# A change to a kernel

A Trainium2 kernel in raw Bass. Each change is traced through the code before it is run; then its result is given, and at the end why.

## The inputs

From the reference program:

~~~python
kernel_name = 'mk_dlrm_tower_d1_rec_r8_40e70d'
~~~

The reference program's inputs, by name, type and shape:

~~~text
r_bottom_output: float32 [512, 128]
ids: int32 [512, 26]
tbl_0: float32 [1000, 128]
tbl_1: float32 [125000, 128]
tbl_2: float32 [12500, 128]
tbl_3: float32 [1250, 128]
tbl_4: float32 [1000, 128]
tbl_5: float32 [1000, 128]
tbl_6: float32 [1250, 128]
tbl_7: float32 [1000, 128]
tbl_8: float32 [12500, 128]
tbl_9: float32 [1250, 128]
tbl_10: float32 [12500, 128]
tbl_11: float32 [12500, 128]
tbl_12: float32 [1250, 128]
tbl_13: float32 [1250, 128]
tbl_14: float32 [1250, 128]
tbl_15: float32 [1000, 128]
tbl_16: float32 [1000, 128]
tbl_17: float32 [1000, 128]
tbl_18: float32 [12500, 128]
tbl_19: float32 [12500, 128]
tbl_20: float32 [12500, 128]
tbl_21: float32 [1000, 128]
tbl_22: float32 [1000, 128]
tbl_23: float32 [1000, 128]
tbl_24: float32 [1000, 128]
tbl_25: float32 [1000, 128]
W_top1: float32 [479, 512]
b_top1: float32 [512]
W_top2: float32 [512, 256]
b_top2: float32 [256]
W_top3: float32 [256, 1]
~~~

## The kernel

This version passes the check below.

~~~python
from contextlib import ExitStack
import concourse.bass as bass
from concourse import mybir
F32 = mybir.dt.float32
F32R = mybir.dt.float32r
I32 = mybir.dt.int32
ALU = mybir.AluOpType
ACT = mybir.ActivationFunctionType
P = 128
BATCH = 512
TILES = BATCH // P
D = 128
TABLE_ROWS = [1000, 125000, 12500, 1250, 1000, 1000, 1250, 1000, 12500, 1250, 12500, 12500, 1250,
              1250, 1250, 1000, 1000, 1000, 12500, 12500, 12500, 1000, 1000, 1000, 1000, 1000]
TABLES = len(TABLE_ROWS)
FEATURES = TABLES + 1
HIDDEN1, HIDDEN2 = 512, 256
ROWS, CHUNKS = 1000, 8
SPREAD = ROWS // CHUNKS
ONE_HOT = [f for f in range(TABLES) if TABLE_ROWS[f] == ROWS][:8]
GATHERED = [f for f in range(TABLES) if f not in ONE_HOT]
POSITIONS = [0] + [f + 1 for f in ONE_HOT] + [f + 1 for f in GATHERED]
FIRST_GATHERED = 1 + len(ONE_HOT)
PER_FILL = 4
GROUPS = [range(i, min(i + PER_FILL, len(GATHERED))) for i in range(0, len(GATHERED), PER_FILL)]
CLASSES = 4
CLASS = P // CLASSES
Z_CHUNKS = -(-FEATURES // CLASSES)
FILL_BANKS = 3
W1_CHUNKS = Z_CHUNKS + 1
W1_PIECE = 2
W1_PIECES = W1_CHUNKS // W1_PIECE
BY_SCALAR = (CHUNKS - 1,)
HALF = P // 2
def order_of_work():
    g = [[("group", t, k) for k in range(len(GROUPS))] for t in range(TILES)]
    look_ups = [("one_hot", n) for n in range(len(ONE_HOT))]
    gram, layer1, turn, layer2, layer3 = ([(kind, t) for t in range(TILES)] for kind in STAGES)
    items = [("bottom",), look_ups[0]]
    early = g[0] + g[1][:-2]
    for n, look_up in enumerate(look_ups[1:]):
        items += [look_up] + early[n:n + 1]
    items += early[len(look_ups) - 1:]
    items += [gram[0]] + g[1][-2:] + [gram[1], layer1[0], g[2][0], turn[0], layer1[1], layer2[0], g[2][1], turn[1],
                                      layer3[0], g[2][2], layer2[1]] + g[2][3:]
    items += [gram[2], layer3[1]] + g[3][:-1] + [layer1[2], g[3][-1], gram[3], turn[2], layer2[2], layer3[2]]
    return items + [layer1[3], turn[3], layer2[3], layer3[3]]
STAGES = ("gram", "layer1", "turn", "layer2", "layer3")
WORK = order_of_work()
FILLS = [w for w in WORK if w[0] in ("bottom", "one_hot", "group", "turn")]
def emptied_by(n):
    return 1 if n < FILLS.index(("one_hot", len(ONE_HOT) - 1)) else n % 2
def fills_of(engine, before):
    return sum(emptied_by(n) == engine for n in range(before))
W1_AFTER = [FILLS.index(("one_hot", len(ONE_HOT) - 3)) + i for i in range(W1_PIECES)]
def looked_up(n):
    return FILLS.index(("one_hot", n)) + 1
def build(nc, bottom, ids, ids_by_table, tables, w1, w2, b2, w3, out):
    with ExitStack() as ctx:
        def sb(name, shape, dt=F32):
            return ctx.enter_context(nc.sbuf_tensor(name, shape, dt))
        def ps(name, shape):
            return ctx.enter_context(nc.psum_tensor(name, shape, F32))
        def sem(name):
            return ctx.enter_context(nc.semaphore(name))
        ids_sb = sb("ids_sb", [P, TILES, TABLES], I32)
        bottom_sb = sb("bottom_sb", [P, TILES, D])
        rows_sb = sb("rows_sb", [P, 2, len(GATHERED), D])
        feat = sb("feat", [P, BATCH, FEATURES])
        z = sb("z", [P, Z_CHUNKS, P])
        z_hi = sb("z_hi", [P, Z_CHUNKS, P], F32R)
        z_lo = sb("z_lo", [P, Z_CHUNKS, P], F32R)
        bottom_hi = sb("bottom_hi", [P, BATCH], F32R)
        bottom_lo = sb("bottom_lo", [P, BATCH], F32R)
        w1_sb = sb("w1_sb", [P, 2, W1_PIECE, HIDDEN1])
        w1_hi = sb("w1_hi", [P, W1_CHUNKS, HIDDEN1], F32R)
        w1_lo = sb("w1_lo", [P, W1_CHUNKS, HIDDEN1], F32R)
        w2_sb = sb("w2_sb", [P, HIDDEN1 // P, HIDDEN2])
        w3_sb = sb("w3_sb", [P, HIDDEN2 // P])
        b2_sb = sb("b2_sb", [P, HIDDEN2 // P])
        h1 = sb("h1", [P, HIDDEN1])
        h1_turned = sb("h1_turned", [P, HIDDEN1 // P, P])
        h2 = sb("h2", [P, HIDDEN2 // P, P])
        y_sb = sb("y_sb", [P, TILES])
        identity = sb("identity", [P, P])
        row_number_i = sb("row_number_i", [P, CHUNKS], I32)
        row_number = sb("row_number", [P, CHUNKS])
        minus_row = sb("minus_row", [P, CHUNKS])
        one = sb("one", [P, 1])
        distance = sb("distance", [P, BATCH])
        ids_bc = sb("ids_bc", [P, 2, BATCH], I32)
        table_sb = sb("table_sb", [P, 2, CHUNKS, D])
        table_hi = sb("table_hi", [P, 2, CHUNKS, D], F32R)
        table_lo = sb("table_lo", [P, 2, CHUNKS, D], F32R)
        one_hot = sb("one_hot", [P, 2, CHUNKS, BATCH], F32R)
        fill_ps = [ps(f"fill_ps{i}", [P, BATCH]) for i in range(FILL_BANKS)]
        gram_ps = ps("gram_ps", [P, CLASS, CLASS])
        h1_ps = [ps(f"h1_ps{i}", [P, HIDDEN1]) for i in range(2)]
        last_ps = ps("last_ps", [P, BATCH])
        h2_ps = [last_ps[:, mb * P:(mb + 1) * P] for mb in range(HIDDEN2 // P)]
        y_ps = last_ps[:, HIDDEN2:HIDDEN2 + TILES]
        ids_loaded = sem("ids_loaded")
        bottom_loaded = sem("bottom_loaded")
        table_loaded = [sem(f"table_loaded{i}") for i in range(2)]
        weights_loaded = sem("weights_loaded")
        w1_loaded = [sem(f"w1_loaded{i}") for i in range(2)]
        w1_hi_ready = sem("w1_hi_ready")
        w1_lo_ready = sem("w1_lo_ready")
        bottom_hi_ready = sem("bottom_hi_ready")
        bottom_lo_ready = sem("bottom_lo_ready")
        gathered = [[sem(f"gathered{t}_{k}") for k in range(len(GROUPS))] for t in range(TILES)]
        cleared = sem("cleared")
        identity_ready = sem("identity_ready")
        iota_ready = sem("iota_ready")
        one_ready = sem("one_ready")
        row_number_ready = sem("row_number_ready")
        minus_row_ready = sem("minus_row_ready")
        hi_ready = sem("hi_ready")
        lo_ready = sem("lo_ready")
        one_hot_ready = sem("one_hot_ready")
        one_hot_chunk_ready = sem("one_hot_chunk_ready")
        distance_ready = sem("distance_ready")
        z_preset = sem("z_preset")
        filled = sem("filled")
        emptied = [sem("emptied_by_vector"), sem("emptied_by_scalar")]
        gram_done = sem("gram_done")
        z_ready = [sem("z_ready_vector"), sem("z_ready_scalar")]
        z_hi_ready = sem("z_hi_ready")
        z_lo_ready = sem("z_lo_ready")
        layer1_done = sem("layer1_done")
        h1_ready = [sem("h1_ready_vector"), sem("h1_ready_scalar")]
        layer2_done = sem("layer2_done")
        h2_ready = [sem("h2_ready_vector"), sem("h2_ready_scalar")]
        layer3_done = sem("layer3_done")
        y_ready = sem("y_ready")
        stored = sem("stored")
        block = ctx.enter_context(nc.Block())
        @block.sync
        def _(sp):
            sp.dma_start(ids_sb[:], ids.rearrange("(p t) f -> p t f", t=TILES)).then_inc(ids_loaded, 16)
            def load_table(n):
                f = ONE_HOT[n]
                sp.dma_start(ids_bc[:, n % 2], ids_by_table[f:f + 1, :].to_broadcast([P, BATCH])).then_inc(table_loaded[n % 2], 16)
                src = tables[f].rearrange("(p c) d -> p c d", c=CHUNKS)
                most = SPREAD // 16 * 16
                sp.dma_start(table_sb[0:most, n % 2], src[0:most]).then_inc(table_loaded[n % 2], 16)
                sp.dma_start(table_sb[most:SPREAD, n % 2], src[most:SPREAD]).then_inc(table_loaded[n % 2], 16)
            def load_w1(i):
                sp.dma_start(w1_sb[:, i % 2], w1[:, i * W1_PIECE:(i + 1) * W1_PIECE]).then_inc(w1_loaded[i % 2], 16)
            load_table(0)
            sp.dma_start(bottom_sb[:], bottom.rearrange("(p t) d -> p t d", t=TILES)).then_inc(bottom_loaded, 16)
            load_table(1)
            load_w1(0)
            load_w1(1)
            for n in range(2, len(ONE_HOT)):
                sp.wait_ge(lo_ready, n - 1)
                sp.wait_ge(one_hot_chunk_ready, len(BY_SCALAR) * (n - 1))
                load_table(n)
            for i in range(2, W1_PIECES):
                sp.wait_ge(w1_lo_ready, i - 1)
                load_w1(i)
            sp.dma_start(w2_sb[:], w2.rearrange("(c p) m -> p c m", p=P)).then_inc(weights_loaded, 16)
            sp.dma_start(w3_sb[:], w3.rearrange("(p c) o -> p (c o)", p=P)).then_inc(weights_loaded, 16)
            sp.dma_start(b2_sb[:], b2.rearrange("(p c) -> p c", p=P)).then_inc(weights_loaded, 16)
            sp.wait_ge(y_ready, 1)
            sp.dma_start(out.rearrange("(p t) o -> p (t o)", t=TILES), y_sb[:]).then_inc(stored, 16)
            sp.wait_ge(stored, 16)
        @block.gpsimd
        def _(pool):
            pool.memset(identity[:], 0.0).then_inc(cleared, 1)
            pool.iota(row_number_i[:], pattern=[[1, CHUNKS]], base=0, channel_multiplier=CHUNKS).then_inc(iota_ready, 1)
            pool.wait_ge(cleared, 1)
            pool.affine_select(out=identity[:], in_=identity[:], compare_op=ALU.not_equal, fill=1.0, base=0,
                               pattern=[[-1, P]], channel_multiplier=1).then_inc(identity_ready, 1)
            pool.memset(one[:], 1.0).then_inc(one_ready, 1)
            pool.wait_ge(ids_loaded, 16)
            for t in range(TILES):
                for k, group in enumerate(GROUPS):
                    if t >= 2:
                        pool.wait_ge(filled, FILLS.index(("group", t - 2, k)) + 1)
                    for i in group:
                        f = GATHERED[i]
                        pool.indirect_dma_start(
                            rows_sb[:, t % 2, i, :], None, tables[f],
                            bass.IndirectOffsetOnAxis(ap=ids_sb[:, t, f:f + 1], axis=0),
                        ).then_inc(gathered[t][k], 16)
        def copy_on(engine):
            return nc.vector.tensor_copy if engine == 0 else nc.scalar.copy
        def empty_fill(eng, engine, n):
            bank = fill_ps[n % FILL_BANKS]
            eng.wait_ge(filled, n + 1)
            item = FILLS[n]
            if item[0] == "bottom":
                src = bank[:].rearrange("d (t p) -> d p t", t=TILES)
                dst = feat[:, :, 0].rearrange("d (p t) -> d p t", t=TILES)
                nc.scalar.copy(bottom_hi[:], bank[:]).then_inc(bottom_hi_ready, 1)
            elif item[0] == "one_hot":
                src, dst = bank[:], feat[:, :, 1 + item[1]]
            elif item[0] == "turn":
                src, dst = bank[:], h1_turned[:].rearrange("n b p -> n (b p)")
            else:
                _, t, k = item
                count, first = len(GROUPS[k]), FIRST_GATHERED + GROUPS[k][0]
                src = bank[:, 0:count * P].rearrange("d (i p) -> d p i", i=count)
                dst = feat[:, t::TILES, first:first + count]
            copy_on(engine)(dst, src).then_inc(emptied[engine], 1)
        def empty_gram(eng, engine, t):
            eng.wait_ge(gram_done, t + 1)
            if t >= 1:
                eng.wait_ge(z_hi_ready, t)
                eng.wait_ge(z_lo_ready, t)
            for j in range(CLASSES):
                if j // 2 != engine:
                    continue
                for c in range(CLASSES):
                    chunks = len(range(c, FEATURES, CLASSES))
                    src = gram_ps[CLASS * j:CLASS * j + FEATURES, :, c:FEATURES:CLASSES]
                    dst = z[CLASS * c:CLASS * c + FEATURES, 0:chunks, CLASS * j:CLASS * (j + 1)]
                    last = copy_on(engine)(dst, src.rearrange("f s g -> f g s"))
            last.then_inc(z_ready[engine], 1)
        @block.vector
        def _(dve):
            nc.vector.memset(z[:], 1.0).then_inc(z_preset, 1)
            dve.wait_ge(iota_ready, 1)
            nc.vector.tensor_copy(row_number[:], row_number_i[:]).then_inc(row_number_ready, 1)
            dve.wait_ge(row_number_ready, 1)
            def make_one_hot(n):
                dve.wait_ge(table_loaded[n % 2], 48 * (n // 2 + 1))
                if n >= 2:
                    dve.wait_ge(filled, looked_up(n - 2))
                for c in (c for c in range(CHUNKS) if c not in BY_SCALAR):
                    last = nc.vector.tensor_scalar(one_hot[0:SPREAD, n % 2, c], ids_bc[0:SPREAD, n % 2],
                                                   row_number[0:SPREAD, c:c + 1], None, ALU.is_equal)
                last.then_inc(one_hot_ready, 1)
                dve.wait_ge(hi_ready, n + 1)
                nc.vector.tensor_tensor(table_lo[0:SPREAD, n % 2], table_sb[0:SPREAD, n % 2],
                                        table_hi[0:SPREAD, n % 2].bitcast(F32), ALU.subtract).then_inc(lo_ready, 1)
            def split_w1(i):
                dve.wait_ge(w1_hi_ready, i + 1)
                nc.vector.tensor_tensor(w1_lo[:, i * W1_PIECE:(i + 1) * W1_PIECE], w1_sb[:, i % 2],
                                        w1_hi[:, i * W1_PIECE:(i + 1) * W1_PIECE].bitcast(F32),
                                        ALU.subtract).then_inc(w1_lo_ready, 1)
            make_one_hot(0)
            make_one_hot(1)
            for item in WORK:
                if item in FILLS:
                    n = FILLS.index(item)
                    if emptied_by(n) == 0:
                        empty_fill(dve, 0, n)
                    if item[0] == "bottom":
                        dve.wait_ge(emptied[1], 1)
                        nc.vector.tensor_tensor(bottom_lo[:].rearrange("d (t p) -> d t p", t=TILES),
                                                feat[:, :, 0].rearrange("d (p t) -> d t p", t=TILES),
                                                bottom_hi[:].bitcast(F32).rearrange("d (t p) -> d t p", t=TILES),
                                                ALU.subtract).then_inc(bottom_lo_ready, 1)
                    if item[0] == "one_hot" and item[1] + 2 < len(ONE_HOT):
                        make_one_hot(item[1] + 2)
                    if n in W1_AFTER:
                        split_w1(W1_AFTER.index(n))
                elif item[0] == "gram":
                    t = item[1]
                    if t == 0:
                        dve.wait_ge(z_preset, 1)
                    empty_gram(dve, 0, t)
                    dve.wait_ge(z_hi_ready, t + 1)
                    nc.vector.tensor_tensor(z_lo[:], z[:], z_hi[:].bitcast(F32), ALU.subtract).then_inc(z_lo_ready, 1)
                elif item[0] == "layer1":
                    t = item[1]
                    dve.wait_ge(layer1_done, t + 1)
                    nc.vector.tensor_scalar_max(h1[0:HALF], h1_ps[t % 2][0:HALF], 0.0).then_inc(h1_ready[0], 1)
                elif item[0] == "layer2":
                    dve.wait_ge(layer2_done, item[1] + 1)
                    for mb in range(HIDDEN2 // P):
                        last = nc.vector.tensor_scalar(h2[0:HALF, mb], h2_ps[mb][0:HALF], b2_sb[0:HALF, mb:mb + 1], 0.0,
                                                       ALU.add, ALU.max)
                    last.then_inc(h2_ready[0], 1)
            dve.wait_ge(layer3_done, 1)
            nc.vector.tensor_copy(y_sb[:], y_ps).then_inc(y_ready, 1)
        @block.scalar
        def _(act):
            def split_table(n):
                act.wait_ge(table_loaded[n % 2], 48 * (n // 2 + 1))
                if n >= 2:
                    act.wait_ge(filled, looked_up(n - 2))
                nc.scalar.copy(table_hi[0:SPREAD, n % 2], table_sb[0:SPREAD, n % 2]).then_inc(hi_ready, 1)
                for at, c in enumerate(BY_SCALAR):
                    done = n * len(BY_SCALAR) + at
                    if done:
                        act.wait_ge(one_hot_chunk_ready, done)
                    nc.scalar.activation(distance[0:SPREAD], ids_bc[0:SPREAD, n % 2], ACT.Abs,
                                         bias=minus_row[0:SPREAD, c:c + 1]).then_inc(distance_ready, 1)
                    act.wait_ge(distance_ready, done + 1)
                    nc.scalar.activation(one_hot[0:SPREAD, n % 2, c], distance[0:SPREAD], ACT.Relu,
                                         bias=one[0:SPREAD], scale=-1.0).then_inc(one_hot_chunk_ready, 1)
            def split_w1(i):
                act.wait_ge(w1_loaded[i % 2], 16 * (i // 2 + 1))
                nc.scalar.copy(w1_hi[:, i * W1_PIECE:(i + 1) * W1_PIECE], w1_sb[:, i % 2]).then_inc(w1_hi_ready, 1)
            act.wait_ge(row_number_ready, 1)
            nc.scalar.mul(minus_row[:], row_number[:], -1.0).then_inc(minus_row_ready, 1)
            act.wait_ge(minus_row_ready, 1)
            act.wait_ge(one_ready, 1)
            split_table(0)
            split_table(1)
            for item in WORK:
                if item in FILLS:
                    n = FILLS.index(item)
                    if emptied_by(n) == 1:
                        empty_fill(act, 1, n)
                    if item[0] == "one_hot" and item[1] + 2 < len(ONE_HOT):
                        split_table(item[1] + 2)
                    if n in W1_AFTER:
                        split_w1(W1_AFTER.index(n))
                elif item[0] == "gram":
                    t = item[1]
                    if t == 0:
                        act.wait_ge(z_preset, 1)
                    empty_gram(act, 1, t)
                    act.wait_ge(z_ready[0], t + 1)
                    act.wait_ge(z_ready[1], t + 1)
                    if t >= 1:
                        act.wait_ge(layer1_done, t)
                    nc.scalar.copy(z_hi[:], z[:]).then_inc(z_hi_ready, 1)
                elif item[0] == "layer1":
                    t = item[1]
                    act.wait_ge(layer1_done, t + 1)
                    nc.scalar.activation(h1[HALF:P], h1_ps[t % 2][HALF:P], ACT.Relu).then_inc(h1_ready[1], 1)
                elif item[0] == "layer2":
                    act.wait_ge(layer2_done, item[1] + 1)
                    for mb in range(HIDDEN2 // P):
                        last = nc.scalar.activation(h2[HALF:P, mb], h2_ps[mb][HALF:P], ACT.Relu, bias=b2_sb[HALF:P, mb:mb + 1])
                    last.then_inc(h2_ready[1], 1)
        @block.tensor
        def _(pe):
            def bank_free(n):
                m = n - FILL_BANKS
                if m >= 0:
                    pe.wait_ge(emptied[emptied_by(m)], fills_of(emptied_by(m), m + 1))
            def all_emptied(n):
                for engine in (0, 1):
                    pe.wait_ge(emptied[engine], fills_of(engine, n))
            def fill(n):
                item = FILLS[n]
                bank = fill_ps[n % FILL_BANKS]
                bank_free(n)
                if item[0] == "bottom":
                    pe.wait_ge(identity_ready, 1)
                    pe.wait_ge(bottom_loaded, 16)
                    for t in range(TILES):
                        last = nc.tensor.transpose(bank[:, t * P:(t + 1) * P], bottom_sb[:, t], identity[:])
                    last.then_inc(filled, 1)
                elif item[0] == "group":
                    _, t, k = item
                    pe.wait_ge(gathered[t][k], 16 * len(GROUPS[k]))
                    for at, i in enumerate(GROUPS[k]):
                        last = nc.tensor.transpose(bank[:, at * P:(at + 1) * P], rows_sb[:, t % 2, i], identity[:])
                    last.then_inc(filled, 1)
                elif item[0] == "turn":
                    for engine in (0, 1):
                        pe.wait_ge(h1_ready[engine], item[1] + 1)
                    for nb in range(HIDDEN1 // P):
                        last = nc.tensor.transpose(bank[:, nb * P:(nb + 1) * P], h1[:, nb * P:(nb + 1) * P], identity[:])
                    last.then_inc(filled, 1)
                else:
                    m = item[1]
                    pe.wait_ge(one_hot_ready, m + 1)
                    pe.wait_ge(one_hot_chunk_ready, len(BY_SCALAR) * (m + 1))
                    pe.wait_ge(lo_ready, m + 1)
                    for c in range(CHUNKS):
                        for part in (table_hi, table_lo):
                            last = nc.tensor.matmul(bank[:], part[0:SPREAD, m % 2, c], one_hot[0:SPREAD, m % 2, c],
                                                    start=(c == 0 and part is table_hi),
                                                    stop=(c == CHUNKS - 1 and part is table_lo))
                    last.then_inc(filled, 1)
            def gram(t, fills_before):
                all_emptied(fills_before)
                if t >= 1:
                    for engine in (0, 1):
                        pe.wait_ge(z_ready[engine], t)
                for s in range(CLASS):
                    for j in range(CLASSES):
                        e = feat[:, TILES * (CLASS * j + s) + t, :]
                        last = nc.tensor.matmul(gram_ps[CLASS * j:CLASS * j + FEATURES, s, 0:FEATURES], e, e,
                                                start=True, stop=True)
                last.then_inc(gram_done, 1)
            def layer1(t):
                into = h1_ps[t % 2]
                if t == 0:
                    pe.wait_ge(bottom_lo_ready, 1)
                    pe.wait_ge(w1_lo_ready, W1_PIECES)
                if t >= 2:
                    for engine in (0, 1):
                        pe.wait_ge(h1_ready[engine], t - 1)
                tile = slice(t * P, (t + 1) * P)
                for x, w in ((bottom_hi, w1_hi), (bottom_hi, w1_lo), (bottom_lo, w1_hi)):
                    nc.tensor.matmul(into[:], x[:, tile], w[:, Z_CHUNKS],
                                     start=(x is bottom_hi and w is w1_hi), stop=False)
                pe.wait_ge(z_hi_ready, t + 1)
                for g in range(Z_CHUNKS):
                    nc.tensor.matmul(into[:], z_hi[:, g], w1_hi[:, g], start=False, stop=False)
                    nc.tensor.matmul(into[:], z_hi[:, g], w1_lo[:, g], start=False, stop=False)
                pe.wait_ge(z_lo_ready, t + 1)
                for g in range(Z_CHUNKS):
                    last = nc.tensor.matmul(into[:], z_lo[:, g], w1_hi[:, g], start=False, stop=(g == Z_CHUNKS - 1))
                last.then_inc(layer1_done, 1)
            def layer2(t, fills_before):
                if t == 0:
                    pe.wait_ge(weights_loaded, 16 * 3)
                all_emptied(fills_before)
                for mb in range(HIDDEN2 // P):
                    for nb in range(HIDDEN1 // P):
                        last = nc.tensor.matmul(h2_ps[mb], w2_sb[:, nb, mb::HIDDEN2 // P], h1_turned[:, nb],
                                                start=(nb == 0), stop=(nb == HIDDEN1 // P - 1))
                last.then_inc(layer2_done, 1)
            def layer3(t):
                for engine in (0, 1):
                    pe.wait_ge(h2_ready[engine], t + 1)
                for mb in range(HIDDEN2 // P):
                    last = nc.tensor.matmul(y_ps[:, t:t + 1], h2[:, mb], w3_sb[:, mb:mb + 1],
                                            start=(mb == 0), stop=(mb == HIDDEN2 // P - 1))
                if t == TILES - 1:
                    last.then_inc(layer3_done, 1)
            fills = 0
            for item in WORK:
                if item in FILLS:
                    fill(fills)
                    fills += 1
                elif item[0] == "gram":
                    gram(item[1], fills)
                elif item[0] == "layer1":
                    layer1(item[1])
                elif item[0] == "layer2":
                    layer2(item[1], fills)
                else:
                    layer3(item[1])
def kernel(**inputs):
    import numpy as np
    import concourse.bacc as bacc
    from concourse.bass_utils import run_bass_kernel_spmd
    nc = bacc.Bacc("TRN2", target_bir_lowering=False, num_devices=1)
    arrays = {}
    def give(name, a):
        a = np.ascontiguousarray(a)
        arrays[name] = a
        return nc.dram_tensor(name, a.shape, mybir.dt.from_np(a.dtype), kind="ExternalInput").ap()
    w1 = np.asarray(inputs["W_top1"])
    pair = np.zeros((FEATURES, FEATURES), np.int64)
    pair[np.triu_indices(FEATURES, k=1)] = np.arange(FEATURES * (FEATURES - 1) // 2)
    pairs = np.zeros((P, W1_CHUNKS, HIDDEN1), w1.dtype)
    for j in range(FEATURES):
        for i in range(j):
            lo, hi = sorted((POSITIONS[i], POSITIONS[j]))
            pairs[CLASS * (j % CLASSES) + i, j // CLASSES] = w1[pair[lo, hi]]
    pairs[FEATURES, 0] = np.asarray(inputs["b_top1"])
    pairs[:, Z_CHUNKS] = w1[w1.shape[0] - D:]
    ids = np.asarray(inputs["ids"])
    out = nc.dram_tensor("y", (BATCH, 1), F32, kind="ExternalOutput").ap()
    build(nc, give("bottom", inputs["r_bottom_output"]), give("ids", ids), give("ids_by_table", ids.T),
          [give(f"tbl_{f}", inputs[f"tbl_{f}"]) for f in range(TABLES)], give("w1", pairs),
          give("w2", inputs["W_top2"]), give("b2", inputs["b_top2"]), give("w3", inputs["W_top3"]), out)
    return run_bass_kernel_spmd(nc, [arrays], core_ids=[0]).results[0]["y"]
~~~

## The check

Each version is built for the chip and then run in the instruction-level simulator with its race detector on. The run must end, and the outputs must be finite and agree with the reference within bounds. A version can fail by a data race, a semaphore race, a deadlock, NaN or inf, wrong values, a read of memory that it has not written, or a refusal by the build. The simulator fills memory that was never written with NaN and refuses most reads of bytes that still belong to an earlier tile.

## Change 1, to the kernel above

~~~diff
--- before.py
+++ after.py
@@ -24,6 +24,7 @@
 PER_FILL = 4
 GROUPS = [range(i, min(i + PER_FILL, len(GATHERED))) for i in range(0, len(GATHERED), PER_FILL)]
 CLASSES = 4
+ROUNDS = 2
 CLASS = P // CLASSES
 Z_CHUNKS = -(-FEATURES // CLASSES)
 FILL_BANKS = 3
@@ -41,9 +42,9 @@
     for n, look_up in enumerate(look_ups[1:]):
         items += [look_up] + early[n:n + 1]
     items += early[len(look_ups) - 1:]
-    items += [gram[0]] + g[1][-2:] + [gram[1], layer1[0], g[2][0], turn[0], layer1[1], layer2[0], g[2][1], turn[1],
-                                      layer3[0], g[2][2], layer2[1]] + g[2][3:]
-    items += [gram[2], layer3[1]] + g[3][:-1] + [layer1[2], g[3][-1], gram[3], turn[2], layer2[2], layer3[2]]
+    items += [gram[0]] + g[1][-2:] + [gram[1], g[2][0], layer1[0], g[2][1], g[2][2]] + g[2][3:] + [gram[2], layer1[1], turn[0], turn[1]]
+    items += [layer2[0], g[3][0], layer2[1], g[3][1], layer3[0], layer1[2], layer3[1]] + g[3][2:-1]
+    items += [turn[2], layer2[2], g[3][-1], gram[3], layer3[2]]
     return items + [layer1[3], turn[3], layer2[3], layer3[3]]
 STAGES = ("gram", "layer1", "turn", "layer2", "layer3")
 WORK = order_of_work()
@@ -52,7 +53,8 @@
     return 1 if n < FILLS.index(("one_hot", len(ONE_HOT) - 1)) else n % 2
 def fills_of(engine, before):
     return sum(emptied_by(n) == engine for n in range(before))
-W1_AFTER = [FILLS.index(("one_hot", len(ONE_HOT) - 3)) + i for i in range(W1_PIECES)]
+BEFORE_GRAM = sum(w in FILLS for w in WORK[:WORK.index(("gram", 0))])
+W1_AFTER = [FILLS.index(("one_hot", len(ONE_HOT) - 2)), FILLS.index(("one_hot", len(ONE_HOT) - 1)), BEFORE_GRAM - 2, BEFORE_GRAM - 1]
 def looked_up(n):
     return FILLS.index(("one_hot", n)) + 1
 def build(nc, bottom, ids, ids_by_table, tables, w1, w2, b2, w3, out):
@@ -67,9 +69,9 @@
         bottom_sb = sb("bottom_sb", [P, TILES, D])
         rows_sb = sb("rows_sb", [P, 2, len(GATHERED), D])
         feat = sb("feat", [P, BATCH, FEATURES])
-        z = sb("z", [P, Z_CHUNKS, P])
-        z_hi = sb("z_hi", [P, Z_CHUNKS, P], F32R)
-        z_lo = sb("z_lo", [P, Z_CHUNKS, P], F32R)
+        z = sb("z", [P, Z_CHUNKS, CLASSES, ROUNDS, CLASS // ROUNDS])
+        z_hi = sb("z_hi", [P, 2, Z_CHUNKS, P], F32R)
+        z_lo = sb("z_lo", [P, 2, Z_CHUNKS, P], F32R)
         bottom_hi = sb("bottom_hi", [P, BATCH], F32R)
         bottom_lo = sb("bottom_lo", [P, BATCH], F32R)
         w1_sb = sb("w1_sb", [P, 2, W1_PIECE, HIDDEN1])
@@ -204,20 +206,23 @@
                 src = bank[:, 0:count * P].rearrange("d (i p) -> d p i", i=count)
                 dst = feat[:, t::TILES, first:first + count]
             copy_on(engine)(dst, src).then_inc(emptied[engine], 1)
-        def empty_gram(eng, engine, t):
-            eng.wait_ge(gram_done, t + 1)
+        def empty_gram(eng, engine, t, r):
+            eng.wait_ge(gram_done, ROUNDS * t + r + 1)
             if t >= 1:
-                eng.wait_ge(z_hi_ready, t)
-                eng.wait_ge(z_lo_ready, t)
+                eng.wait_ge(z_hi_ready, ROUNDS * (t - 1) + r + 1)
+                eng.wait_ge(z_lo_ready, ROUNDS * (t - 1) + r + 1)
+            samples = slice(r * CLASS // ROUNDS, (r + 1) * CLASS // ROUNDS)
             for j in range(CLASSES):
                 if j // 2 != engine:
                     continue
                 for c in range(CLASSES):
                     chunks = len(range(c, FEATURES, CLASSES))
-                    src = gram_ps[CLASS * j:CLASS * j + FEATURES, :, c:FEATURES:CLASSES]
-                    dst = z[CLASS * c:CLASS * c + FEATURES, 0:chunks, CLASS * j:CLASS * (j + 1)]
+                    src = gram_ps[CLASS * j:CLASS * j + FEATURES, samples, c:FEATURES:CLASSES]
+                    dst = z[CLASS * c:CLASS * c + FEATURES, 0:chunks, j, r]
                     last = copy_on(engine)(dst, src.rearrange("f s g -> f g s"))
             last.then_inc(z_ready[engine], 1)
+        def round_of(tensor, r):
+            return tensor.rearrange("k c (j r s) -> k c j r s", j=CLASSES, r=ROUNDS)[:, :, :, r]
         @block.vector
         def _(dve):
             nc.vector.memset(z[:], 1.0).then_inc(z_preset, 1)
@@ -261,9 +266,12 @@
                     t = item[1]
                     if t == 0:
                         dve.wait_ge(z_preset, 1)
-                    empty_gram(dve, 0, t)
-                    dve.wait_ge(z_hi_ready, t + 1)
-                    nc.vector.tensor_tensor(z_lo[:], z[:], z_hi[:].bitcast(F32), ALU.subtract).then_inc(z_lo_ready, 1)
+                    for r in range(ROUNDS):
+                        empty_gram(dve, 0, t, r)
+                    for r in range(ROUNDS):
+                        dve.wait_ge(z_hi_ready, ROUNDS * t + r + 1)
+                        nc.vector.tensor_tensor(round_of(z_lo[:, t % 2], r), z[:, :, :, r], round_of(z_hi[:, t % 2].bitcast(F32), r),
+                                                ALU.subtract).then_inc(z_lo_ready, 1)
                 elif item[0] == "layer1":
                     t = item[1]
                     dve.wait_ge(layer1_done, t + 1)
@@ -314,12 +322,13 @@
                     t = item[1]
                     if t == 0:
                         act.wait_ge(z_preset, 1)
-                    empty_gram(act, 1, t)
-                    act.wait_ge(z_ready[0], t + 1)
-                    act.wait_ge(z_ready[1], t + 1)
-                    if t >= 1:
-                        act.wait_ge(layer1_done, t)
-                    nc.scalar.copy(z_hi[:], z[:]).then_inc(z_hi_ready, 1)
+                    for r in range(ROUNDS):
+                        empty_gram(act, 1, t, r)
+                        act.wait_ge(z_ready[0], ROUNDS * t + r + 1)
+                        act.wait_ge(z_ready[1], ROUNDS * t + r + 1)
+                        if t >= 2:
+                            act.wait_ge(layer1_done, t - 1)
+                        nc.scalar.copy(round_of(z_hi[:, t % 2], r), z[:, :, :, r]).then_inc(z_hi_ready, 1)
                 elif item[0] == "layer1":
                     t = item[1]
                     act.wait_ge(layer1_done, t + 1)
@@ -373,15 +382,16 @@
                     last.then_inc(filled, 1)
             def gram(t, fills_before):
                 all_emptied(fills_before)
-                if t >= 1:
-                    for engine in (0, 1):
-                        pe.wait_ge(z_ready[engine], t)
-                for s in range(CLASS):
-                    for j in range(CLASSES):
-                        e = feat[:, TILES * (CLASS * j + s) + t, :]
-                        last = nc.tensor.matmul(gram_ps[CLASS * j:CLASS * j + FEATURES, s, 0:FEATURES], e, e,
-                                                start=True, stop=True)
-                last.then_inc(gram_done, 1)
+                for r in range(ROUNDS):
+                    if t >= 1:
+                        for engine in (0, 1):
+                            pe.wait_ge(z_ready[engine], ROUNDS * (t - 1) + r + 1)
+                    for s in range(r * CLASS // ROUNDS, (r + 1) * CLASS // ROUNDS):
+                        for j in range(CLASSES):
+                            e = feat[:, TILES * (CLASS * j + s) + t, :]
+                            last = nc.tensor.matmul(gram_ps[CLASS * j:CLASS * j + FEATURES, s, 0:FEATURES], e, e,
+                                                    start=True, stop=True)
+                    last.then_inc(gram_done, 1)
             def layer1(t):
                 into = h1_ps[t % 2]
                 if t == 0:
@@ -394,13 +404,13 @@
                 for x, w in ((bottom_hi, w1_hi), (bottom_hi, w1_lo), (bottom_lo, w1_hi)):
                     nc.tensor.matmul(into[:], x[:, tile], w[:, Z_CHUNKS],
                                      start=(x is bottom_hi and w is w1_hi), stop=False)
-                pe.wait_ge(z_hi_ready, t + 1)
+                pe.wait_ge(z_hi_ready, ROUNDS * (t + 1))
                 for g in range(Z_CHUNKS):
-                    nc.tensor.matmul(into[:], z_hi[:, g], w1_hi[:, g], start=False, stop=False)
-                    nc.tensor.matmul(into[:], z_hi[:, g], w1_lo[:, g], start=False, stop=False)
-                pe.wait_ge(z_lo_ready, t + 1)
+                    nc.tensor.matmul(into[:], z_hi[:, t % 2, g], w1_hi[:, g], start=False, stop=False)
+                    nc.tensor.matmul(into[:], z_hi[:, t % 2, g], w1_lo[:, g], start=False, stop=False)
+                pe.wait_ge(z_lo_ready, ROUNDS * (t + 1))
                 for g in range(Z_CHUNKS):
-                    last = nc.tensor.matmul(into[:], z_lo[:, g], w1_hi[:, g], start=False, stop=(g == Z_CHUNKS - 1))
+                    last = nc.tensor.matmul(into[:], z_lo[:, t % 2, g], w1_hi[:, g], start=False, stop=(g == Z_CHUNKS - 1))
                 last.then_inc(layer1_done, 1)
             def layer2(t, fills_before):
                 if t == 0:
~~~

### Trace

1. The diff in order.
- `ROUNDS = 2` is new.
- `order_of_work` is rewritten from gram[0] on, which moves layer1, turn, layer2, layer3 and g[3] items.
- `W1_AFTER` becomes two look-up fills plus the last two fills before gram[0], and `BEFORE_GRAM` is new.
- `z` becomes [P,7,4,2,16]. `z_hi` and `z_lo` gain a slot dimension of 2.
- `empty_gram` takes a round r, with new counts on `gram_done`, `z_hi_ready`, `z_lo_ready` and `z_ready`. `round_of` is new.
- Vector's gram branch empties two rounds, then subtracts two rounds.
- Scalar's gram branch does empty, wait and copy per round, and its `layer1_done` wait becomes t-1 from t=2.
- PE's `gram` is split in rounds, and `layer1` uses slot t%2 and doubled counts.
- `h1`, `h1_turned`, `h2` and `last_ps` are not altered.

2. Space. The old `z_hi` and `z_lo` took 3584 B each; now they take 7168 B each. Running total per partition:
- ids_sb 416, bottom_sb 2048, rows_sb 18432, feat 55296: 76192.
- z 3584, z_hi and z_lo 14336: 94112.
- bottom_hi/lo 4096, w1_sb 8192, w1_hi/lo 32768: 139168.
- w2 4096, w3 8, b2 8, h1 2048, h1_turned 2048, h2 1024, y 16, identity 512: 148928.
- row tensors 96, one 4, distance 2048, ids_bc 4096: 155172.
- table_sb 8192, table_hi/lo 16384, one_hot 32768: 212516.

The Trainium skill's SBUF page leaves about 208 KiB, about 212,800 B. The margin is about 300 B. If the small tensors are padded to 32 B, 92 B is added, giving 212608. That fits narrowly; the allocator's exact limit is not printed.

3. Do the gram rounds share a PSUM bank? `gram_ps` has 32*32 fp32, 4096 B, two banks. Round 0 is s 0..15, bytes 0..2047; round 1 is the second bank. While PE writes round 1, the engines read round 0 in another bank. Vector takes j 0,1 and Scalar j 2,3, which are different quadrants. At t=1, r=0 PE waits `z_ready` at 1 on both engines; at t=3, r=1 it waits 6, which is t=2's round 1. The count `ROUNDS * (t - 1) + r + 1` covers reuse. Total banks: 3+2+2+1 = 8.

4. The z path. At t=0, r=0 Scalar empties, waits both `z_ready` at 1, and copies round 0 while Vector may write round 1 of z, which is disjoint. At t=1, r=0 both wait `z_hi_ready` and `z_lo_ready` at 1, so round 0 of z is free. Vector gives `z_lo_ready` only after emptying both rounds, but Scalar's rounds within one t need no `z_lo_ready` from that same t, so no cycle forms. For t=2, slot 0, Scalar waits `layer1_done` at 1; Vector's z_lo write follows `z_hi_ready` at 5, which follows that wait. Layer1(3) waits 8 and 8. Shapes: z[:, :, :, r] is [P,7,4,16], and `round_of` of a slot is [P,7,4,16], three free dimensions, all in SBUF. These agree.

5. `W1_AFTER`. Five groups exist, so early has 8 items. The fills are bottom 0, one_hot 0 at 1, one_hot n at 2n for n>=1, groups between, and the last two groups at 15 and 16. BEFORE_GRAM is 17, so the list is [12, 14, 15, 16]: four distinct values, equal to W1_PIECES. Pieces 2 and 3 load after `w1_lo_ready` reaches 1 and 2, which come at 12 and 14. No later piece is needed earlier, so no hang follows.

6. Is the single `h1` still read before it is rewritten? Old order: layer1[0], g[2][0], turn[0], layer1[1]. PE issued turn[0]'s transposes before layer1(1), and matmuls complete in program order, so `layer1_done` at 2 implied that turn[0] had read h1. New order: layer1[0], g[2] groups, gram[2], layer1[1], turn[0], turn[1]. PE now issues layer1(1), whose last matmul raises `layer1_done` to 2, before it issues turn[0].

7. Vector at layer1[1]: `dve.wait_ge(layer1_done, t + 1)` waits 2, then writes `h1[0:HALF]`. Scalar does the same on `h1[HALF:P]`. PE at turn[0]: `pe.wait_ge(h1_ready[engine], item[1] + 1)` waits only for 1, satisfied since layer1[0]. It then reads `h1[:, nb*P:(nb+1)*P]`. Does `bank_free` order the two? It waits for the emptying of the fill three back, a g[2] group, which both engines handle before layer1[1] in WORK. It does not imply that h1's second write has happened, nor does any engine wait for the turn[0] fill before writing. Nothing orders these accesses, and both become ready right after layer1(1).

8. Other effects of the order. turn[0] and turn[1] are both emptied into the one `h1_turned` before layer2[0], whose `all_emptied` waits for both. Layer2(0) therefore reads tile 1's activations, which are wrong values for tile 0 on every schedule.

9. layer2[1] now precedes layer3[0]. The single `h2` can be rewritten after `layer2_done` reaches 2, while PE's layer3(0) waits only `h2_ready` at 1. That is another unordered pair. PE's layer2(1) also writes `last_ps`, with only fill emptying to hold it; g[3][0] is emptied by one engine, so the other engine's read of h2_ps for tile 0 need not be over.

10. Ranking. The space margin is small but the sum fits, and the round split closes. The h1 pair in step 7 has no ordering on any schedule and comes before layer2(0)'s wrong values in step 8. The forecast is a data race on `h1` between the tile 1 relu writes and PE's turn[0] reads.

Verdict before the run: it fails with a data race (chance of passing: 2 in 100).

### Result

The version failed with a data race.

~~~text
RaceCondition: Single-core race (core 0)
WRITE(h1) without proper synchronization with prior op READ(h1) which is PE instruction #619, but this WRITE is only synchronized with PE instructions through #618.
Prior Instruction I-1535 :  PE Matmult wait:S[h1_ready_scalar]>=1 out=[dt.float32@fill_ps0_set:[[512, 128], [1, 128]]] in=[dt.float32@identity_set:[[128, 128], [1, 128]], dt.float32@h1_set:[[512, 128], [1, 128]]] start_tensor_calc=True stop_tensor_calc=True is_transpose=True tile_size=(128, 128) tile_position=(0, 0) 
Current Instruction I-528 : DVE TensorScalarPtr wait:S[layer1_done]>=2 out=[dt.float32@h1_set:[[512, 64], [1, 512]]] in=[dt.float32@h1_ps1_set:[[512, 64], [1, 512]], 0] op0=AluOpType.max reverse0=False op1=AluOpType.bypass reverse1=False apply_transpose=False is_tensor_scalar_addr=False is_scalar_tensor_tensor=False is_tensor_tensor_scan=False negate_second_output=False  update:S[h1_ready_vector]++1
~~~

## Trying a fix

Steps 6 and 7 found it: DVE write I-528, at `layer1_done` >= 2, is unordered with turn[0]'s read I-1535, PE #619. Turn[0] must precede layer1[1]. Reordering is tried for steps 8 and 9 too: second buffers, with the other tensors as they are, exceed step 2's margin of about 300 B.

~~~diff
--- before.py
+++ after.py
@@ -43,6 +43,6 @@
         items += [look_up] + early[n:n + 1]
     items += early[len(look_ups) - 1:]
-    items += [gram[0]] + g[1][-2:] + [gram[1], g[2][0], layer1[0], g[2][1], g[2][2]] + g[2][3:] + [gram[2], layer1[1], turn[0], turn[1]]
-    items += [layer2[0], g[3][0], layer2[1], g[3][1], layer3[0], layer1[2], layer3[1]] + g[3][2:-1]
+    items += [gram[0]] + g[1][-2:] + [gram[1], g[2][0], layer1[0], g[2][1], g[2][2]] + g[2][3:] + [gram[2], turn[0], layer1[1]]
+    items += [layer2[0], g[3][0], turn[1], layer3[0], g[3][1], layer2[1], layer1[2], layer3[1]] + g[3][2:-1]
     items += [turn[2], layer2[2], g[3][-1], gram[3], layer3[2]]
     return items + [layer1[3], turn[3], layer2[3], layer3[3]]
~~~

PE now reads `h1`, `h1_turned` and `h2` for each tile before it raises the count that lets the next tile overwrite them. Layer3(t) also waits for both readers of `last_ps` before layer2(t+1). Space and semaphore counts stay as they were, and every item waits only on earlier or equal items in `WORK`, so no cycle appears. The remaining risk is a fault in the round split that the first race hid; the slot and count checks found none. Chance of passing: 91 in 100.

The patched version passed the check.

The pass bears out the reordering, which cures the fault. The patched version was not run on a chip. Rounds, `z` slots and the early g[2] groups stay. What goes is layer1[1] before turn[0], turn[1] directly behind turn[0], and layer2[1] before layer3[0]. The two changed lines were not tested separately, so the run does not prove separately that moving turn[1] and layer3[0] was needed. Single `h1`, `h1_turned` and `h2` still depend on that order. The "must" before the patch is too strong: a wait by both engines for turn[0]'s fill before the second write of `h1` would also order that pair.

## Why change 1 failed

The code and the message give the rule: a semaphore raised before a read cannot guard it against the next write. Before the change turn[0] preceded layer1[1] on PE, and matmuls complete in program order, so the later count implied that the read was over. The hazard exists on a chip too: the Trainium skill's architecture overview calls unsynchronized concurrent access to the same memory by independent engines a real hazard.

The trace in hindsight. The forecast was right. Steps 6 and 7 decided it.

Step 7's "which both engines handle" is false: turn[0] is fill 24, three back is fill 21, and Scalar alone empties it. Step 8's "wrong values for tile 0 on every schedule" is false: Vector empties fill 24 and Scalar fill 25 into `h1_turned`, unordered, so either may land last.

Step 2's 212516 B recounts correctly, and the runs settle its space doubt, as the build went through. Step 9's `h2` and `last_ps` hazards stand in the failing code but were not reported. The patched version has neither these nor step 8's: it puts `layer2[0]` before `turn[1]` and `layer3[0]` before `layer2[1]`.

To carry over. When a change reorders a shared work list across engines, check for each single buffer whether the semaphore its next writer waits on is still raised after the last read of the old contents, and count how many tiles are now live in it at once.
